# A change to a kernel

A Trainium2 kernel in Tile. Each change is traced through the code before it is run; then its result is given, and at the end why.

## The inputs

From the reference program:

~~~python
kernel_name = 'mk_cond_seq_d1_seqx_r2_a9e13e'
_drawn_inputs = setup_inputs
def setup_inputs(seed: int=0):
    np.random.seed(seed)
    _w = jnp.asarray
    def _rec_inputs():
        import jax
        import jax.numpy as jnp
        _rk = jax.random.key(seed)
        x = 7.22e-05 + 1 * jax.random.normal(jax.random.fold_in(_rk, 1), (2, 2048, 512), jnp.float32)
        _lenS = 2048 - jax.random.randint(jax.random.fold_in(_rk, 7), (2,), 0, max(1, 2048 // 4) + 1, jnp.int32)
        _lenS2 = 2048 - jax.random.randint(jax.random.fold_in(_rk, 8), (2,), 0, max(1, 2048 // 4) + 1, jnp.int32)
        cond_1024 = 0.0061147 + 1.02565 * jax.random.normal(jax.random.fold_in(_rk, 11), (2, 512), jnp.float32)
        return (x, cond_1024)
    x, cond_1024 = _rec_inputs()
    def _L0_cond_setup():
        import jax, jax.numpy as jnp
        import numpy as np
        DIM = 512
        FF_MULT = 2
        EPS = 1e-06
        def _ln(x):
            mu = jnp.mean(x, axis=-1, keepdims=True)
            var = jnp.mean(jnp.square(x - mu), axis=-1, keepdims=True)
            return (x - mu) * jax.lax.rsqrt(var + EPS)
        key = jax.random.key(seed)
        ks = jax.random.split(key, 12)
        b, n, d = (4, 1024, DIM)
        h = FF_MULT * d
        s = lambda fan_in: 1.0 / np.sqrt(fan_in)
        return {'x': jax.random.normal(ks[0], (b, n, d), jnp.float32), 't': jax.random.normal(ks[1], (b, d), jnp.float32), 'ada_w': jax.random.normal(ks[2], (d, 6 * d), jnp.float32) * s(d), 'ada_b': jnp.zeros((6 * d,), jnp.float32), 'ssm_w1': jax.random.normal(ks[3], (d, d), jnp.float32) * s(d), 'ssm_b1': jnp.zeros((d,), jnp.float32), 'ssm_w2': jax.random.normal(ks[4], (d, d), jnp.float32) * s(d), 'ssm_b2': jnp.zeros((d,), jnp.float32), 'ff_w1': jax.random.normal(ks[5], (d, h), jnp.float32) * s(d), 'ff_b1': jnp.zeros((h,), jnp.float32), 'ff_w2': jax.random.normal(ks[6], (h, d), jnp.float32) * s(h), 'ff_b2': jnp.zeros((d,), jnp.float32)}
    _L0_cond_all = _L0_cond_setup()
    _L0_cond_in = {k: v for k, v in _L0_cond_all.items() if k in ('ada_w', 'ada_b', 'ssm_w1', 'ssm_b1', 'ssm_w2', 'ssm_b2', 'ff_w1', 'ff_b1', 'ff_w2', 'ff_b2')}
    del _L0_cond_all
    return {'x': x, 'cond_1024': cond_1024, 'L0_cond_ada_w': _L0_cond_in['ada_w'], 'L0_cond_ada_b': _L0_cond_in['ada_b'], 'L0_cond_ssm_w1': _L0_cond_in['ssm_w1'], 'L0_cond_ssm_b1': _L0_cond_in['ssm_b1'], 'L0_cond_ssm_w2': _L0_cond_in['ssm_w2'], 'L0_cond_ssm_b2': _L0_cond_in['ssm_b2'], 'L0_cond_ff_w1': _L0_cond_in['ff_w1'], 'L0_cond_ff_b1': _L0_cond_in['ff_b1'], 'L0_cond_ff_w2': _L0_cond_in['ff_w2'], 'L0_cond_ff_b2': _L0_cond_in['ff_b2']}
def setup_inputs(seed=0):
    import zlib
    import numpy as np
    out = dict(_drawn_inputs(seed))
    spreads = {'L0_cond_ada_b': (0.0, 0.1),
     'L0_cond_ssm_b1': (0.0, 0.1),
     'L0_cond_ssm_b2': (0.0, 0.1),
     'L0_cond_ff_b1': (0.0, 0.1),
     'L0_cond_ff_b2': (0.0, 0.1)}
    factors = {}
    for name, (base, spread) in spreads.items():
        noise = np.random.default_rng([zlib.crc32(name.encode()), seed]).standard_normal(out[name].shape)
        drawn = base * np.exp(spread * noise) if base else spread * noise
        out[name] = jnp.asarray(drawn.astype(out[name].dtype))
    for name, factor in factors.items():
        out[name] = (out[name] * factor).astype(out[name].dtype)
    return out
~~~

## The kernel

This version passes the check below.

~~~python
from contextlib import ExitStack
import concourse.bass as bass
import concourse.tile as tile
from concourse import mybir
from concourse._compat import with_exitstack
from concourse.masks import make_identity
F32 = mybir.dt.float32
AF = mybir.ActivationFunctionType
ALU = mybir.AluOpType
EPS = 1e-06
HK_A = [
    (1, '-', 1, 0),
    (11, 'n', 10, 11),
    (3, '+', 3, 1),
    (27, '+', 11, 1),
    (26, '-', 27, 8),
    (25, '+', 13, 15),
    (25, '-', 25, 12),
    (24, '-', 27, 2),
    (23, '-', 3, 24),
    (8, '+', 8, 23),
    (8, '+', 0, 8),
    (22, '-', 12, 26),
    (21, 'n', 1, 22),
    (22, '+', 2, 22),
    (9, '-', 9, 11),
    (20, '-', 6, 27),
    (10, '+', 6, 10),
    (19, '-', 9, 10),
    (19, 'n', 26, 19),
    (0, '-', 4, 0),
    (23, '-', 23, 0),
    (4, '+', 4, 27),
    (27, '-', 6, 19),
    (2, '-', 27, 2),
    (5, '+', 5, 11),
    (5, '-', 5, 4),
    (27, '+', 19, 25),
    (27, '-', 27, 5),
    (18, '+', 15, 1),
    (14, '+', 14, 15),
    (15, '-', 21, 14),
    (6, '-', 6, 11),
    (14, '-', 14, 27),
    (7, 'n', 7, 6),
    (6, '+', 7, 27),
    (6, 'n', 23, 6),
    (13, '-', 13, 5),
]
HK_B = [
    (23, '-', 4, 6),
    (22, '-', 0, 23),
    (21, '+', 1, 3),
    (20, '-', 21, 22),
    (19, '-', 7, 21),
    (18, '-', 5, 21),
    (17, '+', 3, 23),
    (16, '-', 18, 23),
    (15, '-', 19, 16),
    (14, '-', 17, 15),
    (13, '-', 20, 14),
    (0, '+', 0, 16),
    (12, '-', 6, 21),
    (11, '+', 2, 23),
    (1, '+', 1, 12),
    (10, '-', 11, 20),
    (9, '-', 12, 10),
    (8, '-', 16, 9),
    (2, '-', 2, 3),
    (7, '-', 6, 7),
]
HK_P = [
    (5, True, 26, 20, ((5, -1), (7, 1))),
    (3, True, 25, 3, ((5, 1), (7, 1))),
    (0, True, 12, 22, ((6, 1),)),
    (2, True, 1, 13, ((1, -1), (7, -1))),
    (5, False, 8, 21, ((1, 1),)),
    (0, False, 21, 0, ((7, 1),)),
    (1, True, 3, 19, ((1, 1),)),
    (2, False, 20, 15, ((3, -1),)),
    (0, False, 22, 18, ((1, 1),)),
    (3, False, 19, 17, ((5, -1),)),
    (2, False, 10, 14, ((5, 1),)),
    (5, False, 23, 12, ((3, 1),)),
    (0, False, 24, 16, ((0, 1),)),
    (1, True, 11, 8, ((0, -1), (2, -1))),
    (5, False, 4, 10, ((2, 1),)),
    (0, False, 2, 23, ((4, -1), (5, -1))),
    (3, False, 27, 1, ((3, 1),)),
    (5, False, 0, 9, ((0, 1),)),
    (1, False, 9, 11, ((4, 1),)),
    (4, True, 18, 14, ()),
    (3, False, 5, 2, ((2, 1),)),
    (0, False, 6, 6, ((2, 1),)),
    (4, False, 15, 5, ((7, -1),)),
    (3, False, 14, 4, ()),
    (0, False, 7, 7, ((3, 1),)),
    (3, False, 13, 11, ((6, 1),)),
]
HK_BANK = {5: "y", 2: "x", 3: "v", 0: "x", 1: "y", 4: "v"}
@with_exitstack
def kernel_body(
    ctx: ExitStack,
    tc: tile.TileContext,
    x: bass.AP,
    cond: bass.AP,
    ada_w: bass.AP,
    ada_b: bass.AP,
    w1: bass.AP,
    b1: bass.AP,
    w2: bass.AP,
    b2: bass.AP,
    fw1: bass.AP,
    fb1: bass.AP,
    fw2: bass.AP,
    fb2: bass.AP,
    out: bass.AP,
):
    nc = tc.nc
    P = 128
    B, N, D = x.shape
    H = fw1.shape[1]
    KD = D // P
    KH = H // P
    C = 4
    TB = C * P
    HT = TB // 2
    NBLK = B * N // TB
    PER_B = N // TB
    NADA = ada_w.shape[1] // D
    const = ctx.enter_context(tc.tile_pool(name="const", bufs=1))
    big = ctx.enter_context(tc.tile_pool(name="big", bufs=8))
    sums = ctx.enter_context(tc.tile_pool(name="sums", bufs=4))
    work = ctx.enter_context(tc.tile_pool(name="work", bufs=1))
    small = ctx.enter_context(tc.tile_pool(name="small", bufs=3))
    ps_t = ctx.enter_context(tc.tile_pool(name="ps_t", bufs=2, space=bass.MemoryType.PSUM))
    ps_g = ctx.enter_context(tc.tile_pool(name="ps_g", bufs=2, space=bass.MemoryType.PSUM))
    ctx.enter_context(tc.manual_schedule())
    x_blk = x.flatten_outer_dims().rearrange("(i p c) d -> i p c d", p=P, c=C)
    out_blk = out.flatten_outer_dims().rearrange("(i p c) d -> i p c d", p=P, c=C)
    G = 32
    IDLE = 5
    R_COND, R_ADA = 0, B * KD
    R_B1 = R_ADA + NADA * KD
    R_FB1 = R_B1 + KD
    ROWS = R_FB1 + KH
    def big_tile(name):
        return big.tile([P, KD, D], F32, tag="big", name=name)
    xs = {}
    def load_x(i, pieces=1):
        xs[i] = big_tile(f"x_{i}")
        for s in range(pieces):
            c = slice(s * C // pieces, (s + 1) * C // pieces)
            nc.sync.dma_start(out=xs[i][:, c, :], in_=x_blk[i][:, c, :])
    ada = {}
    def load_ada(g):
        ada[g] = big_tile(f"ada_{g}")
        nc.sync.dma_start(
            out=ada[g], in_=ada_w[:, g * D : (g + 1) * D].rearrange("(k p) n -> p k n", p=P)
        )
    def load_w(name, w, t=None, eng=nc.sync):
        if t is None:
            t = const.tile([P, w.shape[0] // P, w.shape[1]], F32, tag=name, name=name)
        eng.dma_start(out=t, in_=w.rearrange("(k p) n -> p k n", p=P))
        return t
    def load_row(t, row):
        nc.sync.dma_start(out=t, in_=row.unsqueeze(0).to_broadcast([P, D]))
        return t
    brows = big_tile("brows")
    rows = brows[:ROWS, 2, :P]
    nc.scalar.dma_start(out=rows[R_COND:R_ADA, :], in_=cond.rearrange("b (k p) -> (b k) p", p=P))
    nc.scalar.dma_start(out=rows[R_ADA:R_B1, :], in_=ada_b.rearrange("(k p) -> k p", p=P))
    nc.scalar.dma_start(out=rows[R_B1:R_FB1, :], in_=b1.rearrange("(k p) -> k p", p=P))
    nc.scalar.dma_start(out=rows[R_FB1:ROWS, :], in_=fb1.rearrange("(k p) -> k p", p=P))
    ident = const.tile([P, P], F32, tag="ident", name="ident")
    make_identity(nc, ident)
    load_x(0, 2)
    load_ada(0)
    load_ada(1)
    w1_sb = load_w("w1", w1)
    load_ada(2)
    nc.gpsimd.memset(brows[:, :2, :], 0.0)
    for n, g in enumerate((2, 5)):
        nc.scalar.dma_start(
            out=brows[:B, n, :], in_=ada_b[g * D : (g + 1) * D].unsqueeze(0).to_broadcast([B, D])
        )
    w2_sb = load_w("w2", w2)
    b2_bc = work.tile([P, D], F32, tag="gb", name="gb2_0", bufs=2)
    load_row(b2_bc, b2)
    load_x(1)
    load_ada(3)
    load_ada(4)
    fw1_sb = load_w("fw1", fw1)
    mods = {}
    def modulation(g0, part):
        g = g0 + part
        pa = ps_g.tile([P, D], F32, tag="x", name=f"pada_{g}")
        w = ada[g].rearrange("p k (n m q) -> p k m n q", n=KD, q=G)
        for k in range(KD):
            for m in range(P // G):
                nc.tensor.matmul(
                    pa[m * G : (m + 1) * G, :P],
                    silu[:, k, :],
                    w[:, k, m],
                    start=(k == 0),
                    stop=(k == KD - 1),
                    tile_position=(0, m * G),
                    skip_group_check=True,
                )
        turned = pa[:, P : 2 * P]
        nc.vector.transpose(turned, pa[:, :P])
        turned = turned.rearrange("p (n q) -> p n q", n=KD)
        m = const.tile([P, KD, B], F32, tag=f"mod_{g0}_{part}", name=f"mod_{g0}_{part}")
        bias = colsT[:, R_ADA + g * KD : R_ADA + (g + 1) * KD]
        nc.vector.tensor_tensor(m, turned[:, :, :B], bias.unsqueeze(2).to_broadcast([P, KD, B]), ALU.add)
        mods[g0, part] = m
    gate, gate_rows = {}, {}
    def rows_of_gates(g):
        pa = ps_g.tile([P, D], F32, tag="x", name=f"pada_{g}")
        for k in range(KD):
            nc.tensor.matmul(
                pa[k * G : (k + 1) * G, :],
                silu[:, k, :],
                ada[g][:, k, :],
                start=True,
                stop=True,
                tile_position=(0, k * G),
            )
        r = work.tile([P, D], F32, tag="grows", name=f"grows_{g}", bufs=2)
        nc.vector.tensor_tensor(r, pa, brows[:, (2, 5).index(g), :], ALU.add)
        gate_rows[g] = r
    def make_gate(g, b):
        pg = ps_t.tile([P, D], F32, tag="t", name=f"pgate_{g}_{b}")
        nc.tensor.matmul(pg, pick_bc[:, b, :], gate_rows[g], start=True, stop=True)
        gate[g, b] = pg
    def quarters(lo, hi, a, b):
        return {"11": lo[:, :, a], "12": hi[:, :, a], "21": lo[:, :, b], "22": hi[:, :, b]}
    def sums_of_first(q, s, eng):
        return [
            lambda: eng.tensor_tensor(s[1], q["11"], q["21"], ALU.subtract),
            lambda: eng.tensor_tensor(q["21"], q["21"], q["22"], ALU.add),
            lambda: eng.tensor_tensor(s[0], q["21"], q["11"], ALU.subtract),
            lambda: eng.tensor_tensor(s[2], q["12"], s[0], ALU.subtract),
        ]
    def sums_of_second(q, s, eng, last=None):
        last = last or eng
        return [
            lambda: eng.tensor_tensor(s[1], q["22"], q["12"], ALU.subtract),
            lambda: eng.tensor_tensor(q["12"], q["12"], q["11"], ALU.subtract),
            lambda: eng.tensor_tensor(s[0], q["22"], q["12"], ALU.subtract),
            lambda: last.tensor_tensor(s[2], q["21"], s[0], ALU.subtract),
        ]
    def first_operands(q, s):
        return {"P1": q["11"], "P2": q["12"], "P3": s[2], "P4": q["22"], "P5": q["21"], "P6": s[0], "P7": s[1]}
    def second_operands(q, s):
        return {"P1": q["11"], "P2": q["21"], "P3": q["22"], "P4": s[2], "P5": q["12"], "P6": s[0], "P7": s[1]}
    def thirds(t):
        return [t[:, j] for j in range(3)]
    def weight_of_first(name, w_sb):
        K, M = w_sb.shape[1], w_sb.shape[2]
        tile_s = const.tile([P, 3, K // 2, M // 2], F32, tag=f"{name}_s", name=f"{name}_s")
        s = thirds(tile_s)
        lo, hi = w_sb[:, : K // 2, :], w_sb[:, K // 2 :, :]
        q = quarters(lo, hi, slice(0, M // 2), slice(M // 2, M))
        return first_operands(q, s), sums_of_first(q, s, nc.gpsimd), tile_s
    w2_s, fw2_s = [
        const.tile([P, 3, w.shape[0] // P // 2, D // 2], F32, tag=f"{n}_s", name=f"{n}_s")
        for n, w in (("w2", w2), ("fw2", fw2))
    ]
    def weight_of_second(w_sb, s, gt, engs):
        K = w_sb.shape[1]
        def fold(k):
            engs[k % len(engs)].tensor_tensor(w_sb[:, k, :], w_sb[:, k, :], gt, ALU.mult)
        ops = [lambda k=k: fold(k) for k in range(K)]
        lo, hi = w_sb[:, : K // 2, :], w_sb[:, K // 2 :, :]
        q = {
            "11": lo[:, :, : D // 2],
            "12": lo[:, :, D // 2 :],
            "21": hi[:, :, : D // 2],
            "22": hi[:, :, D // 2 :],
        }
        s = thirds(s)
        return second_operands(q, s), ops + sums_of_second(q, s, nc.gpsimd)
    Q = P // C
    ORDER = ("P1", "P2", "P6", "P5", "P7", "P3", "P4")
    BANK = {"P1": "y", "P6": "y", "P7": "y", "P4": "y", "P2": "x", "P5": "v", "P3": "v"}
    def group(name, kdim, lhs, rhs, after, hooks, parted=(), order=ORDER):
        ps = {}
        for p in order:
            b = BANK[p]
            fresh = b not in ps
            apart = p in parted
            if fresh:
                ps[b] = [
                    ps_g.tile([P, 2, HT], F32, tag=b, name=f"p{b}_{name}_{n}") for n in range(1 + apart)
                ]
            for j in range(2):
                for k in range(kdim):
                    nc.tensor.matmul(
                        ps[b][j * apart][:, j, :],
                        lhs(p, j, k),
                        rhs(p, j, k),
                        start=(fresh and j * (not apart) == 0 and k == 0),
                        stop=(p in ("P2", "P3", "P4") and k == kdim - 1),
                        skip_group_check=True,
                    )
                if apart:
                    after(p, {b: ps[b][j]}, slice(j, j + 1))
            if not apart:
                after(p, {b: ps[b][0]}, slice(0, 2))
            for op in hooks.get(p, ()):
                op()
    def hook(hooks, places, ops):
        for n, op in enumerate(ops):
            hooks.setdefault(places[min(n, len(places) - 1)], []).append(op)
    class Norm:
        def __init__(self, i, which):
            self.i, self.which, self.name = i, which, f"{which}_{i}"
            self.xn = {}
        def stats(self):
            n = self.name
            self.mv = small.tile([P, C, nc.vector.BN_AGGR_DIM], F32, tag="mv", name=f"mv{n}")
            def op(c):
                st = small.tile([P, nc.vector.BN_STATS_DIM], F32, tag="st", name=f"st{n}_{c}")
                nc.vector.bn_stats(st, xs[self.i][:, c, :])
                nc.vector.bn_aggr(self.mv[:, c, :], st)
            return [lambda c=c: op(c) for c in range(C)]
        def scales(self, on_dve=False):
            n, v = self.name, nc.gpsimd
            ve = small.tile([P, C], F32, tag="ve", name=f"ve{n}")
            v.tensor_scalar(ve, self.mv[:, :, 1], EPS, None, ALU.add)
            r = small.tile([P, C], F32, tag="r", name=f"r{n}")
            v.tensor_tensor(r, ve, minus_half, ALU.pow)
            e = small.tile([P, C], F32, tag="e", name=f"e{n}")
            self.rstd = small.tile([P, C], F32, tag="rstd", name=f"rstd{n}")
            self.nmr = small.tile([P, C], F32, tag="nmr", name=f"nmr{n}")
            if on_dve:
                v = nc.vector
                v.tensor_tensor(e, r, ve, ALU.mult)
                v.scalar_tensor_tensor(e, e, -0.5, r, ALU.mult, ALU.mult)
                v.scalar_tensor_tensor(self.rstd, e, 1.5, r, ALU.add, ALU.mult)
                v.scalar_tensor_tensor(self.nmr, self.mv[:, :, 0], -1.0, self.rstd, ALU.mult, ALU.mult)
                return
            v.tensor_tensor(e, r, r, ALU.mult)
            v.tensor_tensor(e, e, ve, ALU.mult)
            v.tensor_scalar(e, e, -0.5, 1.5, ALU.mult, ALU.add)
            v.tensor_tensor(self.rstd, r, e, ALU.mult)
            v.tensor_tensor(self.nmr, self.mv[:, :, 0], self.rstd, ALU.mult)
            v.tensor_scalar(self.nmr, self.nmr, -1.0, None, ALU.mult)
        def blocks(self):
            return work.tile([P, C, KD, C, Q], F32, tag="blocks", name=f"blocks{self.name}")
        def normal(self, c, eng=None, on_pe=False):
            if c == 0:
                self.nT = big_tile(f"nT{self.name}")
                self.xn = self.blocks().rearrange("p m k c q -> p m (k c q)") if on_pe else self.nT
            t = self.xn[:, c, :]
            x_c = xs[self.i][:, c, :]
            if eng is None:
                nc.scalar.activation(
                    t, x_c, AF.Identity, bias=self.nmr[:, c : c + 1], scale=self.rstd[:, c : c + 1]
                )
            else:
                eng.tensor_scalar(
                    t, x_c, self.rstd[:, c : c + 1], self.nmr[:, c : c + 1], ALU.mult, ALU.add
                )
        def turn(self, c):
            if c == 0:
                self.bl = self.blocks()
            nc.vector.transpose(
                self.bl[:, :, :, c, :].rearrange("p m k q -> p k m q"),
                self.nT[:, c, :].rearrange("p (k m q) -> p k m q", k=KD, m=C),
            )
        def move(self, engs=(nc.sync,), part=range(C)):
            for a in range(C):
                for m in part:
                    engs[m % len(engs)].dma_start(
                        out=self.nT[m * Q : (m + 1) * Q, a, :],
                        in_=self.bl[a * Q : (a + 1) * Q, m].rearrange("p k c q -> p (k c q)"),
                    )
        def transpose(self, k, pt=None):
            if pt is None:
                pt = ps_t.tile([P, TB], F32, tag="t", name=f"pt{self.name}_{k}")
            for c in range(C):
                nc.tensor.transpose(
                    pt[:, c * P : (c + 1) * P], self.xn[:, c, k * P : (k + 1) * P], ident
                )
            return pt
        def modulate(self, k, pt=None, eng=None):
            b = self.i // PER_B
            g0 = 0 if self.which == 1 else 3
            shift, scale = [mods[g0, part][:, k, b : b + 1] for part in range(2)]
            dst = self.nT.rearrange("p a (k c q) -> p a k c q", k=KD, c=C)[:, :, k]
            src = dst if pt is None else pt.rearrange("p (c a q) -> p a c q", c=C, a=C)
            if pt is None:
                dst = src = self.nT[:, :, k * P : (k + 1) * P]
            if eng is None:
                nc.scalar.activation(dst, src, AF.Identity, bias=shift, scale=scale)
            else:
                eng.tensor_scalar(dst, src, scale, shift, ALU.mult, ALU.add)
        def turned(self, on_dve=()):
            return [
                lambda k=k: self.modulate(k, self.transpose(k), nc.vector if k in on_dve else None)
                for k in range(KD)
            ]
        def moved(self, engs=(None,)):
            return [lambda k=k: self.modulate(k, eng=engs[k % len(engs)]) for k in range(KD)]
        def registers(self):
            h = self.nT.rearrange("p a (k h r) -> p a k h r", k=KD, h=2)
            return [h[:, :, k, col] for k in range(KD) for col in range(2)] + [
                forms[:, n] for n in range(16)
            ]
        def summed(self, eng, last=None):
            s = thirds(sums.tile([P, 3, C, KD // 2, HT // C], F32, tag="s", name=f"nS{self.name}"))
            h = self.nT.rearrange("p a (k h r) -> p a k h r", k=KD, h=2)
            lo, hi = h[:, :, : KD // 2], h[:, :, KD // 2 :]
            q = {
                "11": lo[:, :, :, 0],
                "12": lo[:, :, :, 1],
                "21": hi[:, :, :, 0],
                "22": hi[:, :, :, 1],
            }
            self.ops = second_operands(q, s)
            return sums_of_second(q, s, eng, last)
    def hidden(name, rhs, wops, bT, func, lo, hi, g, hooks, order=ORDER):
        m0 = 2 * g
        half = bT.shape[1] // 2
        def part(h, col):
            return h[:, m0 : m0 + 2, col * HT : (col + 1) * HT]
        s1, u2, s5 = part(lo, 0), part(lo, 1), part(hi, 1)
        def bias(r):
            cols = bT[:, r * half + m0 : r * half + m0 + 2]
            return cols.unsqueeze(2).to_broadcast([P, 2, HT])
        def after(p, ps, _):
            if p == "P1":
                nc.vector.tensor_tensor(s1, ps["y"], bias(0), ALU.add)
            elif p == "P2":
                nc.vector.tensor_tensor(s1, ps["x"], s1, ALU.add)
                nc.scalar.activation(s1, s1, func)
            elif p == "P6":
                nc.vector.tensor_tensor(u2, ps["y"], bias(0), ALU.add)
            elif p == "P5":
                nc.vector.tensor_tensor(s5, ps["v"], bias(1), ALU.add)
            elif p == "P7":
                nc.vector.tensor_tensor(s5, ps["y"], s5, ALU.add)
                nc.scalar.activation(s5, s5, func)
            elif p == "P3":
                nc.vector.tensor_tensor(u2, ps["v"], u2, ALU.add)
                nc.scalar.activation(u2, u2, func)
            else:
                for j in range(2):
                    nc.scalar.activation(
                        hi[:, m0 + j, :HT], ps["y"][:, j, :], func, bias=bT[:, half + m0 + j : half + m0 + j + 1]
                    )
        group(
            name,
            KD // 2,
            lambda p, j, k: wops[p][:, k, (m0 + j) * P : (m0 + j + 1) * P],
            lambda p, j, k: rhs[p][:, :, k, :].rearrange("p a (c q) -> p c a q", q=Q),
            after,
            hooks,
            order=order,
        )
    def residual(name, i, hops, wops, kdim, hooks, last=False, order=ORDER):
        xt = xs[i]
        F = D // 2
        q = {
            "11": xt[:, 0:2, :F],
            "12": xt[:, 0:2, F:],
            "21": xt[:, 2:4, :F],
            "22": xt[:, 2:4, F:],
        }
        dest = {"P1": "11", "P2": "11", "P6": "12", "P5": "22", "P7": "22", "P3": "12", "P4": "21"}
        def after(p, ps, js):
            d = q[dest[p]][:, js]
            nc.vector.tensor_tensor(d, ps[BANK[p]][:, js], d, ALU.add)
            if last and p in ("P7", "P4"):
                s = slice(2 + js.start, 2 + js.stop)
                f = slice(F, D) if p == "P7" else slice(0, F)
                nc.sync.dma_start(out=out_blk[i][:, s, f], in_=xt[:, s, f])
        parted = ("P1", "P6", "P7", "P4") if last else ()
        group(name, kdim, hops, lambda p, j, k: wops[p][:, k, :], after, hooks, parted, order)
    def biases(i, gb):
        return [
            lambda c=c: nc.gpsimd.tensor_tensor(xs[i][:, c, :], xs[i][:, c, :], gb, ALU.add)
            for c in range(C)
        ]
    def gate_bias(g, b, row, name):
        t = load_row(work.tile([P, D], F32, tag="gb", name=name, bufs=2), row)
        return t, lambda: nc.vector.tensor_tensor(t, gate[g, b], t, ALU.mult)
    def store(i, half):
        s = slice(half * C // 2, (half + 1) * C // 2)
        nc.sync.dma_start(out=out_blk[i][:, s, :], in_=xs[i][:, s, :])
    forms = const.tile([P, 16, C, HT // C], F32, tag="forms", name="forms")
    hA_0 = forms[:, :8].rearrange("p n a r -> p (n a r)").rearrange("p (k t) -> p k t", k=KD)
    def sums_of_registers(program, reg, engs):
        def op(n, d, f, a, b):
            eng = engs[n % len(engs)]
            if f == "n":
                nc.vector.scalar_tensor_tensor(reg[d], reg[a], -1.0, reg[b], ALU.mult, ALU.subtract)
            else:
                eng.tensor_tensor(reg[d], reg[a], reg[b], ALU.add if f == "+" else ALU.subtract)
        return [lambda z=(n,) + step: op(*z) for n, step in enumerate(program)]
    class First:
        def __init__(self, i, rhs, hooks, order=ORDER, hA=None):
            if hA is None:
                hA = big_tile(f"hA_{i}")
            self.i, self.lo, self.hi = i, hA[:, : KD // 2, :], hA[:, KD // 2 :, :]
            hidden(f"hA_{i}", rhs, w1_ops, b1T, AF.Gelu, self.lo, self.hi, 0, hooks, order)
        def summed(self, eng):
            s = thirds(sums.tile([P, 3, KD // 2, HT], F32, tag="s", name=f"hSA_{self.i}"))
            q = quarters(self.lo, self.hi, slice(0, HT), slice(HT, TB))
            self.ops = first_operands(q, s)
            return sums_of_first(q, s, eng)
        def __call__(self, p, j, k):
            return self.ops[p][:, k, j * P : (j + 1) * P]
    class Second:
        def __init__(self, i):
            self.i, self.lo, self.hi = i, big_tile(f"hClo_{i}"), big_tile(f"hChi_{i}")
            self.parts = {}
        def group(self, g, rhs, hooks):
            hidden(f"hC_{self.i}_{g}", rhs, fw1_ops, fb1T, AF.Gelu_apprx_tanh, self.lo, self.hi, g, hooks)
        def products(self, fa, fb, hooks):
            ends = {b: n for n, (b, *_) in enumerate(HK_P)}
            starts = [(n, b) for n, (b, fresh, *_) in enumerate(HK_P) if fresh]
            stops = set(ends.values())
            for n, b in starts:
                stops |= {max([m for m in range(n) if HK_P[m][0] == b], default=ends[b])}
            ps = {
                b: ps_g.tile([P, 2, HT], F32, tag=tag, name=f"p{tag}_hC_{self.i}_{b}")
                for b, tag in HK_BANK.items()
            }
            left = [sum(d == r for (*_, rs) in HK_P for r, _ in rs) for d in range(8)]
            fresh_dest, done = set(range(8)), []
            def dest(d):
                f, col = d // 2, d % 2
                h = (self.lo, self.hi)[f // 2]
                return h[:, 2 * (f % 2) : 2 * (f % 2) + 2, col * HT : (col + 1) * HT]
            def activate():
                for d in done:
                    for j in range(2):
                        h = dest(d)[:, j]
                        m = 2 * (d // 2) + j
                        nc.scalar.activation(h, h, AF.Gelu_apprx_tanh, bias=fb1T[:, m : m + 1])
                done.clear()
            for n, (b, fresh, ra, rb, reads) in enumerate(HK_P):
                for j in range(2):
                    nc.tensor.matmul(
                        ps[b][:, j, :],
                        fa[ra][:, j * P : (j + 1) * P],
                        fb[rb].rearrange("p a (c q) -> p c a q", q=Q),
                        start=(fresh and j == 0),
                        stop=(n in stops),
                        skip_group_check=True,
                    )
                for d, sign in reads:
                    if d not in fresh_dest:
                        op = ALU.add if sign > 0 else ALU.subtract
                        nc.vector.tensor_tensor(dest(d), dest(d), ps[b], op)
                for d, sign in reads:
                    if d in fresh_dest:
                        nc.scalar.activation(dest(d), ps[b], AF.Identity, scale=float(sign))
                        fresh_dest.discard(d)
                activate()
                for d, _ in reads:
                    left[d] -= 1
                    if not left[d]:
                        done.append(d)
                for op in hooks.get(n, ()):
                    op()
            activate()
        def summed(self, g, eng):
            s = thirds(sums.tile([P, 3, 2, HT], F32, tag="s", name=f"hSC_{self.i}_{g}"))
            r = slice(2 * g, 2 * g + 2)
            q = quarters(self.lo[:, r, :], self.hi[:, r, :], slice(0, HT), slice(HT, TB))
            self.parts[g] = first_operands(q, s)
            return sums_of_first(q, s, eng)
        def __call__(self, p, j, k):
            return self.parts[k // 2][p][:, k % 2, j * P : (j + 1) * P]
    def run(ops):
        for op in ops:
            op()
    EARLY, ALL = ("P1", "P2", "P6", "P5", "P7"), ORDER
    FIRST = ("P1", "P2", "P5", "P6", "P7", "P3", "P4")
    n1 = {0: Norm(0, 1), 1: Norm(1, 1)}
    minus_half = const.tile([P, C], F32, tag="minus_half", name="minus_half")
    nc.gpsimd.memset(minus_half, -0.5)
    silu = const.tile([P, KD, G], F32, tag="silu", name="silu")
    nc.gpsimd.memset(silu, 0.0)
    unread = small.tile([P, C], F32, tag="unread", name="unread", bufs=1)
    nc.scalar.activation(unread, minus_half, AF.Silu)
    colsT = const.tile([P, ROWS], F32, tag="colsT", name="colsT")
    pt = ps_t.tile([P, 512], F32, tag="t", name="rowsT")
    b1T = colsT[:, R_B1:R_FB1]
    fb1T = colsT[:, R_FB1:ROWS]
    idle = ps_g.tile([P, C, P], F32, tag="v", name="idle")
    for n in range(IDLE):
        if n == IDLE - 1:
            nc.tensor.transpose(pt[:, :ROWS], rows, ident[:ROWS, :ROWS])
        nc.tensor.matmul(
            idle, ident, ident.unsqueeze(1).to_broadcast([P, C, P]), start=True, stop=True
        )
    run(n1[0].stats())
    nc.vector.tensor_copy(colsT, pt[:, :ROWS])
    nc.scalar.activation(
        silu[:, :, :B].rearrange("p k b -> p b k"),
        colsT[:, R_COND:R_ADA].rearrange("p (b k) -> p b k", b=B),
        AF.Silu,
    )
    for g in (1, 4):
        rows_g = colsT[:, R_ADA + g * KD : R_ADA + (g + 1) * KD]
        nc.vector.tensor_scalar(rows_g, rows_g, 1.0, None, ALU.add)
    pick = const.tile([P, B], F32, tag="pick", name="pick")
    nc.vector.tensor_reduce(
        pick,
        ident.rearrange("p (k q) -> p q k", q=G)[:, :B, :],
        axis=mybir.AxisListType.X,
        op=ALU.add,
    )
    pick_bc = const.tile([P, B, P], F32, tag="pick_bc", name="pick_bc")
    nc.vector.tensor_copy(pick_bc, pick.unsqueeze(2).to_broadcast([P, B, P]))
    n1[0].scales(on_dve=True)
    w1_ops, w1_sums, _ = weight_of_first("w1", w1_sb)
    run(w1_sums)
    modulation(0, 0)
    for c in range(C):
        n1[0].normal(c, nc.vector if c % 2 else None, on_pe=True)
    modulation(0, 1)
    pts = {}
    def transposed(k):
        pts[k] = n1[0].transpose(k, ps_g.tile([P, TB], F32, tag="yv"[k % 2], name=f"pt1_0_{k}"))
    for k in range(KD):
        transposed(k)
    for k in range(KD):
        n1[0].modulate(k, pts[k], nc.vector if k % 2 else None)
    n1_sums = n1[0].summed(nc.vector)
    run(n1_sums[:2])
    load_ada(5)
    fw2_sb = load_w("fw2", fw2)
    gb, hA = {2: b2_bc}, {}
    found = {}
    def ssm_gate():
        make_gate(2, 0)
        found["w2"] = weight_of_second(w2_sb, w2_s, gate[2, 0], (nc.vector,))
    def gb2_0():
        nc.vector.tensor_tensor(b2_bc, gate[2, 0], b2_bc, ALU.mult)
    def fold2(lo, hi):
        return [lambda k=k: found["w2"][1][k]() for k in range(lo, hi)]
    hooks = {}
    hook(hooks, ("P1",), n1_sums[2:3])
    hook(hooks, ("P2",), [lambda: rows_of_gates(2)] + n1_sums[3:])
    st = n1[1].stats()
    hook(hooks, ("P5",), [ssm_gate, gb2_0] + biases(0, b2_bc) + fold2(0, 1))
    hook(hooks, ("P6",), fold2(1, 7))
    hook(hooks, ("P3", "P7"), st[:2])
    hook(hooks, ("P7",), [lambda: modulation(3, 0)])
    hA[0] = First(0, n1[0].ops, hooks, ("P1", "P2", "P5", "P6", "P3", "P7", "P4"), hA_0)
    w2_ops = found["w2"][0]
    hA_sums = hA[0].summed(nc.vector)
    run(hA_sums[:2])
    hooks = {}
    hook(hooks, ("P1",), hA_sums[2:3] + st[2:] + [n1[1].scales] + fold2(7, 8))
    hook(hooks, ("P2",), hA_sums[3:] + [lambda c=c: n1[1].normal(c, on_pe=True) for c in range(C)])
    hook(hooks, ("P6",), [lambda: modulation(3, 1)])
    hook(hooks, ("P7", "P3", "P4"), n1[1].turned())
    n2 = {0: Norm(0, 2)}
    st = n2[0].stats()
    hook(hooks, ("P3",), st[:2])
    fw1_ops, fw1_sums, fw1_s = weight_of_first("fw1", fw1_sb)
    hook(hooks, ("P2",), fw1_sums[:1])
    hook(hooks, ("P5",), fw1_sums[1:2])
    residual("oA_0", 0, hA[0], w2_ops, KD // 2, hooks, order=FIRST)
    n1_sums = n1[1].summed(nc.vector)
    run(st[2:3] + n1_sums[:2] + st[3:])
    hooks = {}
    hook(hooks, ("P1",), n1_sums[2:3] + [n2[0].scales])
    hook(hooks, ("P2",), n1_sums[3:] + [lambda c=c: n2[0].normal(c) for c in range(C)])
    hook(hooks, ("P2",), biases(1, gb[2]) + fw1_sums[2:])
    hook(hooks, ("P6",), [lambda: rows_of_gates(5)])
    hook(hooks, ("P6", "P6", "P7", "P7"), [lambda c=c: n2[0].turn(c) for c in range(C)])
    hook(hooks, ("P7",), [lambda: n2[0].move((nc.sync,), (0, 1))])
    fb2_bc = work.tile([P, D], F32, tag="gb", name="gb5_0", bufs=2)
    load_row(fb2_bc, fb2)
    load_x(2)
    gb[5] = fb2_bc
    hA[1] = First(1, n1[1].ops, hooks, FIRST)
    def ff_gate():
        make_gate(5, 0)
        found["fw2"] = weight_of_second(fw2_sb, fw2_s, gate[5, 0], (nc.vector,))
    def fold5(lo, hi):
        return [lambda k=k: found["fw2"][1][k]() for k in range(lo, hi)]
    def gb5_0():
        nc.vector.tensor_tensor(fb2_bc, gate[5, 0], fb2_bc, ALU.mult)
    n2[0].move((nc.scalar,), (2, 3))
    hA_sums = hA[1].summed(nc.vector)
    run(hA_sums[:2])
    n1[2] = Norm(2, 1)
    st = n1[2].stats()
    hooks = {}
    hook(hooks, ("P1",), hA_sums[2:3])
    hook(hooks, ("P2",), hA_sums[3:])
    hook(hooks, ("P2", "P5", "P5", "P6"), st)
    hook(hooks, ("P6",), [n1[2].scales])
    hook(hooks, ("P5",), n2[0].moved())
    hook(hooks, ("P6",), [ff_gate])
    hook(hooks, ("P7",), n2[0].summed(nc.gpsimd) + [lambda c=c: n1[2].normal(c) for c in range(C)])
    turns = [lambda c=c: n1[2].turn(c) for c in range(C)]
    residual("oA_1", 1, hA[1], w2_ops, KD // 2, hooks, order=FIRST)
    hC = Second(0)
    n2[1] = Norm(1, 2)
    hooks = {}
    hook(hooks, ("P1",), [gb5_0] + biases(0, gb[5]))
    hook(hooks, ("P1", "P1", "P2"), turns)
    hook(hooks, ("P2",), [n1[2].move])
    hook(hooks, ("P3", "P4"), fold5(0, 2))
    hC.group(0, n2[0].ops, hooks)
    hooks = {}
    hook(hooks, ("P1", "P1", "P2", "P6"), hC.summed(0, nc.gpsimd))
    hook(hooks, ("P2",), n1[2].moved())
    hook(hooks, ("P6",), n1[2].summed(nc.gpsimd))
    hook(hooks, ("P1", "P2", "P6", "P5"), n2[1].stats())
    hook(hooks, ("P5",), [n2[1].scales])
    hook(hooks, ("P1", "P2", "P6", "P5", "P7", "P3"), fold5(2, 8))
    hC.group(1, n2[0].ops, hooks)
    fw2_ops = found["fw2"][0]
    fa = [fw1_sb[:, k, f * 2 * P : (f + 1) * 2 * P] for f in range(4) for k in range(KD)] + [
        fw1_s[:, s, k, c * 2 * P : (c + 1) * 2 * P] for s in range(3) for k in range(2) for c in range(2)
    ]
    fb, fa_sums = {}, sums_of_registers(HK_A, fa, (nc.vector,))
    def take(n):
        ops = fa_sums[:n]
        del fa_sums[:n]
        return ops
    hooks = {}
    hook(hooks, ("P1",), [lambda: load_w("fw1", fw1, fw1_sb, nc.scalar)])
    hook(hooks, ("P1",), fold5(8, 12) + hC.summed(1, nc.gpsimd))
    hook(hooks, ("P2", "P6", "P6", "P5"), [lambda c=c: n2[1].normal(c) for c in range(C)])
    hook(hooks, ("P5", "P7", "P3", "P4"), [lambda c=c: n2[1].turn(c) for c in range(C)])
    hook(hooks, ("P4",), [lambda: n2[1].move((nc.sync, nc.scalar))])
    hook(hooks, ("P3", "P3", "P4", "P4"), take(4))
    hA[2] = First(2, n1[2].ops, hooks)
    n1[3] = Norm(3, 1)
    hooks = {}
    hook(hooks, ("P1",), [lambda: load_x(3)] + take(5))
    hook(hooks, ("P1",), n2[1].moved() + biases(2, gb[2]))
    fb[1] = n2[1].registers()
    hook(hooks, ("P2", "P6"), sums_of_registers(HK_B, fb[1], (nc.gpsimd,)))
    hook(hooks, ("P2",) * 6 + ("P6",) * 5 + ("P5",) * 6 + ("P7",) * 4 + ("P3",) * 3, take(24))
    hook(hooks, ("P5", "P7", "P3", "P4"), n1[3].stats())
    hook(hooks, ("P3",), [lambda: store(0, 0)])
    residual("oC_0", 0, hC, fw2_ops, KH // 2, hooks)
    store(0, 1)
    fold = None
    for i in range(1, NBLK):
        nxt, nx2, last = i + 1 < NBLK, i + 2 < NBLK, i + 1 == NBLK
        hC = Second(i)
        hooks = {}
        if i == 1:
            hook(hooks, range(0, 26), take(len(fa_sums)))
        if i == 1:
            hook(hooks, (0,), [n1[i + 2].scales])
        if nxt:
            hook(hooks, (1, 2, 3, 4), hA[i + 1].summed(nc.gpsimd))
        hook(hooks, (6, 7, 8, 9), biases(i, gb[5]))
        if nx2:
            hook(hooks, (12, 14, 16, 18), [lambda c=c: n1[i + 2].normal(c) for c in range(C)])
            hook(hooks, (14, 16, 18, 20), [lambda c=c: n1[i + 2].turn(c) for c in range(C)])
            hook(hooks, (20,), [n1[i + 2].move])
        if fold:
            hook(hooks, (2, 6, 23, 25), fold[:4])
        hook(hooks, (20,), hC.summed(0, nc.gpsimd))
        hC.products(fa, fb[i], hooks)
        hooks = {}
        hook(hooks, EARLY, hC.summed(1, nc.gpsimd if nxt else nc.vector))
        if nxt:
            if nx2:
                hook(hooks, ("P7",), n1[i + 2].moved())
            if fold:
                hook(hooks, EARLY, fold[4:8])
                hook(hooks, ("P7",), fold[8:])
            n2[i + 1] = Norm(i + 1, 2)
            hook(hooks, ("P3", "P4"), n2[i + 1].stats())
            residual(f"oA_{i + 1}", i + 1, hA[i + 1], w2_ops, KD // 2, hooks)
        else:
            for p in EARLY:
                run(hooks.get(p, ()))
        fold = None
        hooks = {}
        if i + 3 < NBLK:
            n1[i + 3] = Norm(i + 3, 1)
            hook(hooks, ("P1",), [lambda: load_x(i + 3)])
        if nxt:
            hook(hooks, ("P1",), [lambda: n2[i + 1].scales(on_dve=not nx2)])
            hook(hooks, ("P1",), [lambda c=c: n2[i + 1].normal(c) for c in range(C)])
            turns = ("P2", "P2", "P6") if nx2 else ("P1",)
            hook(hooks, turns, [lambda c=c: n2[i + 1].turn(c) for c in range(C)])
            hook(hooks, turns[-1:], [lambda: n2[i + 1].move((nc.sync, nc.scalar))])
        if i + 3 < NBLK:
            hook(hooks, ("P5", "P7", "P3", "P4"), n1[i + 3].stats())
            hook(hooks, ("P4",), [n1[i + 3].scales])
        refold2 = (i + 2) % PER_B == 0 and nx2
        if refold2:
            b = (i + 2) // PER_B
            gb[2], multiply_2 = gate_bias(2, b, b2, f"gb2_{b}")
            hook(hooks, ("P1",), [lambda: load_w("w2", w2, w2_sb)])
        if nx2:
            if refold2:
                hook(hooks, ("P1",), [lambda: make_gate(2, b)])
                hook(hooks, ("P6",), [multiply_2])
            hook(hooks, ("P1", "P2"), n1[i + 2].summed(nc.gpsimd))
            hook(hooks, ("P6",) if refold2 else ("P2", "P6"), biases(i + 2, gb[2]))
        if nxt:
            moved = n2[i + 1].moved((None,) if nx2 else (None, nc.vector))
            hook(hooks, ("P7",) if nx2 else ("P5", "P7", "P5", "P7"), moved)
        hook(hooks, ("P3",), [lambda: store(i, 0)])
        refold5 = (i + 1) % PER_B == 0 and nxt
        if refold5:
            b = (i + 1) // PER_B
            gb[5], multiply_5 = gate_bias(5, b, fb2, f"gb5_{b}")
        if nxt:
            late = {}
            def form(eng):
                fb[i + 1] = n2[i + 1].registers()
                return sums_of_registers(HK_B, fb[i + 1], (eng,))
            if not nx2:
                hook(hooks, ("P7",) * 9 + ("P3",) * 6 + ("P4",), [lambda n=n: late_form(n) for n in range(len(HK_B))])
                def late_form(n):
                    if n == 0:
                        late["ops"] = form(nc.vector)
                    late["ops"][n]()
        residual(f"oC_{i}", i, hC, fw2_ops, KH // 2, hooks, last)
        if not last:
            store(i, 1)
        if nx2:
            run(form(nc.gpsimd))
        if refold5:
            load_w("fw2", fw2, fw2_sb)
            make_gate(5, b)
            fw2_ops, fold = weight_of_second(fw2_sb, fw2_s, gate[5, b], (nc.vector,))
        hooks = {}
        if refold5:
            hook(hooks, ("P6",), [multiply_5])
        if refold2:
            w2_ops, w2_fold = weight_of_second(w2_sb, w2_s, gate[2, b], (nc.vector,))
            hook(hooks, ALL, w2_fold)
        if nx2:
            hA[i + 2] = First(i + 2, n1[i + 2].ops, hooks)
_INS = [
    "x",
    "cond_1024",
    "L0_cond_ada_w",
    "L0_cond_ada_b",
    "L0_cond_ssm_w1",
    "L0_cond_ssm_b1",
    "L0_cond_ssm_w2",
    "L0_cond_ssm_b2",
    "L0_cond_ff_w1",
    "L0_cond_ff_b1",
    "L0_cond_ff_w2",
    "L0_cond_ff_b2",
]
_OUTS = [((2, 2048, 512), "float32")]
def kernel(**inputs):
    import numpy as _np
    import concourse.bacc as _bacc
    import concourse.tile as _tile
    from concourse import mybir as _mybir
    from concourse.bass_utils import run_bass_kernel_spmd as _run
    nc = _bacc.Bacc("TRN2", target_bir_lowering=False, num_devices=1)
    arrays, args = {}, []
    for name in _INS:
        a = _np.ascontiguousarray(inputs[name])
        arrays[f"in_{name}_dram"] = a
        args.append(
            nc.dram_tensor(
                f"in_{name}_dram", a.shape, _mybir.dt.from_np(a.dtype), kind="ExternalInput"
            ).ap()
        )
    for i, (shape, dtype) in enumerate(_OUTS):
        dt = _mybir.dt.from_np(_np.dtype(dtype))
        args.append(nc.dram_tensor(f"out_{i}_dram", shape, dt, kind="ExternalOutput").ap())
    with _tile.TileContext(nc) as tc:
        kernel_body(tc, *args)
    r = _run(nc, [arrays], core_ids=[0])
    got = tuple(r.results[0][f"out_{i}_dram"] for i in range(len(_OUTS)))
    return got[0]
~~~

## The check

Each version is built for the chip and then run in the instruction-level simulator with its race detector on. The run must end, and the outputs must be finite and agree with the reference within bounds. A version can fail by a data race, a semaphore race, a deadlock, NaN or inf, wrong values, a read of memory that it has not written, or a refusal by the build. The simulator fills memory that was never written with NaN and refuses most reads of bytes that still belong to an earlier tile. Tile gives a tile its slot at its first write; tiles of one tag take their slots in the order in which the code first writes them, while other ready work may be reordered; a deadlock over slots is found when the kernel is built. The race detector takes semaphore waits and drains, with what follows from them, as order. Queue order serves between TensorE's matmuls and transposes, except in the row-tile case below; on another engine it does not order a compute instruction's write after an earlier compute instruction's read, whatever the distance. It also counts as data races, when nothing orders them, two engines on one PSUM bank and 32-partition quadrant, reads included; two matmuls from different row tiles of one tiling mode into one bank and quadrant; and two Pool instructions in which different Q7 cores both read or both write the same 16 partitions, the cores being counted from each operand's start partition. A wait on an engine's compute instruction covers its earlier compute instructions. Most reads of SBUF or PSUM bytes last written under another tensor's name are refused, padding included.

## Change 1, to the kernel above

~~~diff
--- before.py
+++ after.py
@@ -519,7 +519,7 @@
             self.parts = {}
         def group(self, g, rhs, hooks):
             hidden(f"hC_{self.i}_{g}", rhs, fw1_ops, fb1T, AF.Gelu_apprx_tanh, self.lo, self.hi, g, hooks)
-        def products(self, fa, fb, hooks):
+        def products(self, fa, fb, hooks, last=False):
             ends = {b: n for n, (b, *_) in enumerate(HK_P)}
             starts = [(n, b) for n, (b, fresh, *_) in enumerate(HK_P) if fresh]
             stops = set(ends.values())
@@ -552,14 +552,16 @@
                         stop=(n in stops),
                         skip_group_check=True,
                     )
-                for d, sign in reads:
-                    if d not in fresh_dest:
-                        op = ALU.add if sign > 0 else ALU.subtract
-                        nc.vector.tensor_tensor(dest(d), dest(d), ps[b], op)
-                for d, sign in reads:
-                    if d in fresh_dest:
-                        nc.scalar.activation(dest(d), ps[b], AF.Identity, scale=float(sign))
-                        fresh_dest.discard(d)
+                fresh_reads = [r for r in reads if r[0] in fresh_dest]
+                other_reads = [r for r in reads if r not in fresh_reads]
+                fresh_dest -= {d for d, _ in fresh_reads}
+                for turn in (fresh_reads, other_reads)[:: 1 if last else -1]:
+                    for d, sign in turn:
+                        if turn is fresh_reads:
+                            nc.scalar.activation(dest(d), ps[b], AF.Identity, scale=float(sign))
+                        else:
+                            op = ALU.add if sign > 0 else ALU.subtract
+                            nc.vector.tensor_tensor(dest(d), dest(d), ps[b], op)
                 activate()
                 for d, _ in reads:
                     left[d] -= 1
@@ -698,13 +700,13 @@
     hooks = {}
     hook(hooks, ("P1",), hA_sums[2:3])
     hook(hooks, ("P2",), hA_sums[3:])
-    hook(hooks, ("P2", "P5", "P5", "P6"), st)
-    hook(hooks, ("P6",), [n1[2].scales])
-    hook(hooks, ("P5",), n2[0].moved())
-    hook(hooks, ("P6",), [ff_gate])
+    hook(hooks, ("P2", "P6", "P6", "P5"), st)
+    hook(hooks, ("P5",), [n1[2].scales])
+    hook(hooks, ("P6",), n2[0].moved())
+    hook(hooks, ("P5",), [ff_gate])
     hook(hooks, ("P7",), n2[0].summed(nc.gpsimd) + [lambda c=c: n1[2].normal(c) for c in range(C)])
     turns = [lambda c=c: n1[2].turn(c) for c in range(C)]
-    residual("oA_1", 1, hA[1], w2_ops, KD // 2, hooks, order=FIRST)
+    residual("oA_1", 1, hA[1], w2_ops, KD // 2, hooks)
     hC = Second(0)
     n2[1] = Norm(1, 2)
     hooks = {}
@@ -768,7 +770,7 @@
         if fold:
             hook(hooks, (2, 6, 23, 25), fold[:4])
         hook(hooks, (20,), hC.summed(0, nc.gpsimd))
-        hC.products(fa, fb[i], hooks)
+        hC.products(fa, fb[i], hooks, last)
         hooks = {}
         hook(hooks, EARLY, hC.summed(1, nc.gpsimd if nxt else nc.vector))
         if nxt:
~~~

### Trace

1. The diff by hunks.
 - `products` gains `last=False`; no buffer.
 - The read loop in `products`: the reads are split into `fresh_reads` and `other_reads`; the order of the two turns depends on `last`. It touches `dest(d)` in hC tiles (SBUF), `ps[b]` (PSUM tags x, y, v), VectorE and ScalarE.
 - Hooks of `oA_1`: stats of n1[2], scales, `n2[0].moved()` and `ff_gate` move between P5 and P6; the order of products becomes ORDER in place of FIRST.
 - The loop call passes `last`.

2. The split by hand. `fresh_reads = [r for r in reads if r[0] in fresh_dest]`; `reads` is a tuple of (d, sign) pairs; `other_reads` is the complement, as no d is repeated within one entry. Entry 0: reads (5,-1),(7,1): both fresh. Entry 1: (5,1),(7,1): both other. Entry 2: (6,1) fresh. Entry 3: (1,-1) fresh, (7,-1) other. Entry 13: (0,-1),(2,-1): 0 was taken at entry 13? Entry 11 `(5, False, 23, 12, ((3, 1),))` makes 3 fresh, entry 12 makes 0 fresh, so at 13 d=0 is other and d=2 fresh. Entry 15: (4,-1) fresh, (5,-1) other. The sets equal the old ones.

3. `fresh_dest -= {...}`: is it a rebinding that makes a local unbound? `fresh_dest, done = set(range(8)), []` is assigned in `products` itself and the loop is in the same function, so the augmented assignment works in place on a local. No nested function reads `fresh_dest`; `activate` uses `done` and `dest`.

4. `turn is fresh_reads`: two separate lists, even when empty, so identity tells them apart. `(a, b)[:: 1 if last else -1]` parses as a slice whose step is the conditional. last=False gives (other, fresh), the old order; last=True gives fresh first. The loop variable is `turn`, local to `products`; the method `turn` belongs to Norm and is not shadowed.

5. For last=True (i = 7), does the swap of order disturb data? Fresh and other reads of one entry have different d, so different `dest` regions; both only read `ps[b]`. The two engines reading one bank and quadrant must be ordered; Tile tracks same-bank pairs of two engines within a tensor and serializes them, as in the old order. Trace order changes only which is first. `activate()` follows both. The values are the same.

6. `last` in the loop: `nxt, nx2, last = ...` is set at the loop's top before the call. `last` in `residual` is a separate parameter.

7. `oA_1` with ORDER = P1, P2, P6, P5, P7, P3, P4. Banks: P1 y fresh, P2 x fresh, P6 y, P5 v fresh, P7 y, P3 v, P4 y. The chain scheme: y accumulates P1, then P1+P6, then P1+P6+P7, then P4 as well; x takes P2; v takes P5, then P5+P3. FIRST kept the same relative order within each bank: y P1,P6,P7,P4 and v P5,P3. So each `after` sees the same PSUM content in both orders. `residual.after` adds ps to `q[dest[p]]`; P6 and P3 go to "12", P5 and P7 to "22": sums, independent of order apart from rounding. `oA_2` and later use ORDER with this function.

8. Tag slots: ps_g bufs=2. Under ORDER tiles are first written y, x, v; under FIRST also y, x, v. The ring per tag is unchanged in count. `ff_gate` calls `make_gate(5, 0)`, which takes a ps_t tile of tag "t", bufs=2.

9. Hooks order under the new version. P2: hA_sums[3:], st[0]. P6 now: hooks list built as st[1], st[2], then `n2[0].moved()` (4 ops). P5 then: st[3], scales, ff_gate. P7: n2[0].summed then n1[2].normal. The places tuple ("P2","P6","P6","P5") with 4 st ops: st[0] at P2, st[1] and st[2] at P6, st[3] at P5. P6 runs before P5 under ORDER. Stats: `self.mv` is allocated when `stats()` is called; all four columns are written by P5, and `scales` follows st[3] in the same list. Good. Old: P5 then P6, equal positions; so the hook content stays with the third and fourth slots.

10. Does the swap of P6 and P5 change when sums are needed? Operands of the lhs: `hA[1].ops` P6 reads s[0], P5 reads q["21"] (first_operands). hA_sums[:2] run before: s[1], and q21 += q22. hA_sums[2] at P1 writes s[0] = q21 - q11. hA_sums[3] at P2 writes s[2]. P6 needs s[0], traced at P1's hook, before P6: present. P5 needs modified q21: present. P7 s[1] present. P3 s[2] written at P2, before P3. Does any in-place change precede a use of the old value? P1 q11, P2 q12 and P4 q22 are unaltered.

11. Right-hand side: w2_ops of `weight_of_second`: P6 s[0], P5 q["12"] modified, P7 s[1], P3 q22, P4 s[2]. All of found["w2"][1] was traced: 4 folds and 4 sums make 8 ops; fold2(0,1), fold2(1,7), fold2(7,8) cover 0 to 7, in earlier groups. Complete.

12. `ff_gate`: `make_gate(5,0)` reads `gate_rows[5]`, from rows_of_gates(5) at P6 in hA_1, traced earlier. fw2 weight ops are created lazily: `found["fw2"]` is read in fold5 during hC group 0, after. gb5_0 at hC P1 uses gate[5,0], made at P5: present. Does gate[5,0]'s ps_t slot collide? Tag "t" holders: gate[2,0] and gate[5,0], with pt1_1 transposes before. gate[2,0] was allocated in hA_0; its last reader was fold2/gb2_0. The order of first writes in tag t is unchanged, since n2[0].moved() passes no pt and takes no PSUM tile.

13. `n2[0].moved()` at P6 reads nT filled by `move` DMAs ((0,1) at P7 of hA_1 and (2,3) before residual); traced before. `n2[0].summed` at P7 after moved at P6: modulate precedes sums. n2[0].ops used in hC.group: set at hook-building time by `summed` being called in the hook line. nT tile for n2[0] already created; evaluating `quarters` views is fine.

14. xs hazards: does residual's xt write conflict with n1[2]'s stats? Those read xs[2], residual writes xs[1]. `n2[0]` reads nothing of xs here. small-pool tags mv, st, ve, r, e, rstd, nmr bufs=3: tile order is unchanged.

15. Deadlock over slots under a manual schedule: engine queues follow written order. PE in `oA_1`: P6 before P5; make_gate's matmul now stands after P5's matmuls, followed by P7. It waits for a t slot, freed by gate[2,0] (last reader on VectorE fold, earlier) or by pt tiles of n1[1] read by ScalarE, earlier. No later instruction is waited on. v bank: P5's tile waits on the ring's previous v tiles, read by VectorE earlier in trace. VectorE's P6 add waits only on PE P6. No cycle.

16. Weighing: the control flow is legal, accumulation order within each bank is unchanged, every operand is written before its read. The riskiest new access is P6 reading s[0] one product earlier, closed by `hook(hooks, ("P1",), hA_sums[2:3])`. The forecast is that the check is met.

Verdict before the run: it passes the check (chance of passing: 94 in 100).

### Result

The version passed the check. It also gave the right result on a Trainium2 chip.

## Why change 1 passed

A near version read memory that it had not written, or went out of bounds:

~~~text
RuntimeError: Attempt to read data for sbuf tensor mv1_2_574 (id: 81) accessed memory that's potentially conflicting with
  - mv1_0_132 (line 322, id: 26)
~~~

From that version to this one:

~~~diff
--- before.py
+++ after.py
@@ -701,8 +701,8 @@
     hook(hooks, ("P1",), hA_sums[2:3])
     hook(hooks, ("P2",), hA_sums[3:])
-    hook(hooks, ("P2", "P5", "P5", "P6"), st)
-    hook(hooks, ("P6",), [n1[2].scales])
-    hook(hooks, ("P5",), n2[0].moved())
-    hook(hooks, ("P6",), [ff_gate])
+    hook(hooks, ("P2", "P6", "P6", "P5"), st)
+    hook(hooks, ("P5",), [n1[2].scales])
+    hook(hooks, ("P6",), n2[0].moved())
+    hook(hooks, ("P5",), [ff_gate])
     hook(hooks, ("P7",), n2[0].summed(nc.gpsimd) + [lambda c=c: n1[2].normal(c) for c in range(C)])
     turns = [lambda c=c: n1[2].turn(c) for c in range(C)]
~~~

The new default order in `residual("oA_1", ...)` swaps two products: `FIRST` runs `P5` before `P6`, while `ORDER` runs `P6` before `P5`. Hooks run in the order of the products, so the old labels of `st` and `n1[2].scales` could not both stay. `n1[2].scales` reads `self.mv[:, :, 1]`, all four columns, and each column is written only when its `bn_aggr(self.mv[:, c, :], st)` is traced.

The near version kept `("P2", "P5", "P5", "P6")` and `("P6",), [n1[2].scales]`. Under `ORDER` its columns 0 and 3 were then written at `P2` and `P6`, and `scales` ran at `P6`, before `P5` wrote columns 1 and 2. Tag "mv" has bufs=3, and `mv1_2` is the fourth tile after `mv1_0`, `mv1_1` and `mv2_0`, so it takes the slot of `mv1_0`. The message names exactly that pair: a read of `mv1_2` over bytes of `mv1_0`. The reader is likely the `tensor_scalar` into `ve`.

In this version `("P2", "P6", "P6", "P5")` and `("P5",), [n1[2].scales]` put the fourth column and then `scales` in the `P5` list, after `P6`. In the kernel before the change `order=FIRST` protected the old labels. The rule, from the code and the message: a read may not be traced before its writers.

The trace in hindsight. The forecast was right. Step 9 decided it: it placed columns 1 and 2 at `P6`, column 3 at `P5`, and `scales` after it, which is the point where the near version broke.

Step 2 is false in "Entry 11 ... makes 3 fresh": destination 3 is first read at entry 7, `(2, False, 20, 15, ((3, -1),))`; entry 11 is a later read. The split of the sets is unaffected.

Step 16 named `P6` reading `s[0]` as the riskiest access; the near run shows the statistics were the sharper one. The pass settles the doubts in steps 12 and 15 about the slot of `make_gate(5, 0)`. No step rested on left-out lines.

To carry over. When the product order of a group changes, replay the hook lists in the new order and check that every column of a statistics tile is written before the operation that reads the whole tile.
